# A change to a kernel

A Trainium2 kernel in raw Bass. Each change is traced through the code before it is run; then its result is given, and at the end why.

## The inputs

The reference program's inputs, by name, type and shape:

~~~text
x: float32 [32, 128, 128]
ctx_2048: float32 [32, 77, 256]
mask_BxS2_if0: int32 [32, 77]
g_xattn: float32 [2]
g_ffn: float32 [2]
L0_xattn_Wq: float32 [128, 1024]
L0_xattn_Wkv: float32 [256, 2048]
L0_xattn_null_kv: float32 [2, 64]
L0_xattn_Wout: float32 [1024, 128]
L0_xattn_ln_scale: float32 [128]
L0_xattn_ln_bias: float32 [128]
L0_ffn_w1: float32 [512, 128]
L0_ffn_conv_w: float32 [512, 1, 3]
L0_ffn_conv_b: float32 [512]
L0_ffn_w2: float32 [128, 512]
L1_xattn_W_in: float32 [128, 128]
L1_xattn_b_in: float32 [128]
L1_xattn_g_res: float32 [128]
L1_xattn_g_init: float32 [256]
L1_ffn_Wg: float32 [128, 8]
L1_ffn_W1: float32 [8, 128, 512]
L1_ffn_b1: float32 [8, 512]
L1_ffn_W2: float32 [8, 512, 128]
L1_ffn_b2: float32 [8, 128]
~~~

## The kernel

This version passes the check below. Parts that the changes do not touch are left out, as marked.

~~~python
from contextlib import ExitStack
import numpy as np
import concourse.bass as bass
from concourse import mybir
F32 = mybir.dt.float32
F32R = mybir.dt.float32r
BF16 = mybir.dt.bfloat16
I32 = mybir.dt.int32
U32 = mybir.dt.uint32
ALU = mybir.AluOpType
ACT = mybir.ActivationFunctionType
AX = mybir.AxisListType
MAGIC = 1.5 * 2.0**23
LN_EPS = 1e-5
XATTN_EPS = 1e-6
QUANT_FLOOR = 1e-5
PATCH_CLIP = 65536.0
def need(eng, sem, count):
    if isinstance(count, int) and count <= 0:
        return
    eng.wait_ge(sem, count)
def chain(eng, sem, count):
    done = [0]
    def link(ins, wait=need):
        done[0] += 1
        ins.then_inc(sem, 1)
        wait(eng, sem, count + done[0])
    return link
def build(nc, a, out):
    B, S, D = a["x"].shape
    J, C = a["ctx_2048"].shape[1:]
    INNER = a["L0_xattn_Wq"].shape[1]
    DH = a["L0_xattn_null_kv"].shape[1]
    H = INNER // DH
    F = a["L0_ffn_w1"].shape[0]
    E = a["L1_ffn_Wg"].shape[1]
    FF = a["L1_ffn_W1"].shape[2]
    assert S == 128 and D == 128 and C == 256 and DH == 64 and B % 4 == 0
    GB = 4
    NG = B // GB
    QH = H // 4
    JN = J + 1
    CC = C // 128
    FC = F // 128
    FFC = FF // 128
    SCALE = DH**-0.5
    CAP = B * S + 128
    TILES = 2 * B * S // 128 + E
    PADS = 2 * E
    DX = D + 1
    POWERS = 12
    CT_LAST = 4 * (NG - 2) + 3 + 8 + 1
# ... lines 53 to 57 left out
    with ctx:
        def sb(name, shape, dtype=F32):
            return ctx.enter_context(nc.sbuf_tensor(name, shape, dtype))
        def sem(name):
            return ctx.enter_context(nc.semaphore(name))
        x_res = sb("x_res", [128, B, D])
        G = sb("G", [128, 2, GB, H, JN])
# ... lines 65 to 76 left out
        before = sb("before", [128, 128], BF16)
# ... lines 78 to 108 left out
        V = sb("V", [JN, 2, H, DH + 1])
# ... lines 110 to 128 left out
        pick = sb("pick", [J, S])
        xs = sb("xs", [128, 2, 2, DX])
        result_row = sb("result_row", [128, B, 2])
        xsT = sb("xsT", [128, S])
# ... lines 133 to 153 left out
        row_f = sb("row_f", [128, 2])
        row_out = sb("row_out", [128, 4, 1], U32)
        pad_row = sb("pad_row", [1, E], I32)
        tile_no = sb("tile_no", [1, TILES])
        tile_at = sb("tile_at", [1, 2, TILES], I32)
        n_rows = sb("n_rows", [1, 4, E])
        best_all = sb("best_all", [128, B, 2])
# ... lines 161 to 163 left out
        def part(n):
            taken[0] += n
            assert taken[0] <= 2 * GB * H * JN
            return flat[:, taken[0] - n:taken[0]]
        wq = part(INNER)
        wk = part(CC * INNER).rearrange("p (c n) -> p c n", c=CC)
# ... lines 170 to 177 left out
        b2r = flat[:, 2 * E * FF:2 * E * FF + E * D].rearrange("p (e d) -> p e d", e=E)
        eW2 = flat[:, E * FF:2 * E * FF].rearrange("p (e c d) -> p e c d", e=E, c=FFC)
        wv = ffn[:, :, :].rearrange("p (c a) n -> p c (a n)", c=CC)
        eq = attnT[:, :, :, :].rearrange("p a c s -> p (a c s)")[:, 0:16 * J].bitcast(BF16).rearrange(
# ... lines 182 to 195 left out
        with ExitStack() as first:
            def weights(name, shape):
                return first.enter_context(nc.sbuf_tensor(name, shape, F32R))
# ... lines 199 to 201 left out
        eb1 = sb("eb1", [128, E, FF])
        xt = sb("xt", [128, 4, DX])
        xtT = sb("xtT", [128, 2, 128])
        hb = sb("hb", [128, 2, FF])
        hbT = sb("hbT", [128, 2, FFC, 128])
        ye = sb("ye", [128, 4, D])
        pads = sb("pads", [128, PADS, DX])
        yg = pads[:, :, :].rearrange("p t d -> p (t d)")[:, 0:4 * GB * D].rearrange("p (i b k d) -> p i b k d", i=2, b=GB, k=2)
        bank = [ctx.enter_context(nc.psum_tensor(f"bank{i}", [128, 512], F32)) for i in range(8)]
        SC, PT, AV, YH, GC, VO, T1, T2 = bank
        edge_d = nc.dram_tensor("edge_d", (B, S), F32, kind="Internal").ap()
        xe_d = nc.dram_tensor("xe_d", (E * CAP + 128 * E, DX), F32, kind="Internal").ap()
        ye_d = nc.dram_tensor("ye_d", (2 * B * S + 128 * PADS, D), F32, kind="Internal").ap()
        plug_d = nc.dram_tensor("plug_d", (B, S), BF16, kind="Internal").ap()
        ld_names = ["wq", "wk", "x0", "x1", "wv", "wout", "len", "small", "row", "edge", "plug_st", "plug", "moe"]
        ld = {n: sem(f"loaded_{n}") for n in ld_names}
        ld_rows = [sem(f"loaded_rows{i}") for i in range(2)]
        ld_patch = [sem(f"loaded_patch{i}") for i in range(2)]
        prep_pe = sem("prep_pe")
        prep_act = sem("prep_act")
        prep_dve = sem("prep_dve")
        prep_pool = sem("prep_pool")
        prep_chain = sem("prep_chain")
        prep_split = sem("prep_split")
        edge_ready = sem("edge_ready")
        plug_ready = sem("plug_ready")
        wsum_ready = sem("wsum_ready")
        wtap_ready = sem("wtap_ready")
        w2t_ready = sem("w2t_ready")
        gates_ready = sem("gates_ready")
        shift_ready = sem("shift_ready")
        main_ready = sem("main_ready")
        names = """s_done pT_done av_done oT_done G_done V_done xT_done conv_done qT_done w2_done hT_done
            T3_done L1_done T4_done gate_done dep_done cT_done y_done
            exp_ready oT_ready pT_ready G_ready xThi_ready T3_ready cThi_ready hT_ready tanh_ready qT_ready xsT_ready
            norm_ready sub_ready V_ready h1_ready h3_ready xTlo_ready cTlo_ready pick_ready conv_ready z_ready
            xq_ready x3_ready x4_ready xs_ready hp_ready dep_ready gate_taken y_taken x2_ready
            st1 st2 st3 st4 sty stc rs1 rs2 rs3 rs4 rsy rsc q_ready xb_ready cv_ready
            c_soft c_norm c_y c_st c_h2 c_conv c_gate c_pool1 c_pool2 c_pool3 c_pool4 c_pooly c_poolc
            g_exp stored c_moe moe_sum mask_ready pos_done pos_taken row_ready so_far_ready c_row
            scattered0 scattered1 n_done rows_known tiles_known padded xt_in0 xt_in1 xt_in2 xt_in3 xT_out xT_in
            h_out hb_in hbT_out hbT_in y_out ye_in ye_st0 ye_st1 ye_st2 ye_st3 pads_ready id_ready out_id got0 got1""".split()
        m = {n: sem(n) for n in names}
        raw_sem = [sem(f"raw_{n}") for n in ("y", "x", "x2", "x3", "x4", "c")]
        def valid(b, n=B):
            return not isinstance(b, int) or 0 <= b < n
        def apart(eng, sem, count):
            if isinstance(count, int) and count <= 0:
                return
            if not isinstance(count, int):
                at = counts[eng.engine]
                eng.reg_mov(at, count)
                count = at
            eng.wait_ge(main_ready, 1)
            eng.wait_ge(sem, count)
        def upto(n, last):
            return min(n, last) if isinstance(n, int) else n
        def back(b, q, k, d):
            return b + (q - d) // 4, (q - d) % 4, (k + (q - d) // 4) % 4
        def program(eng, slot):
            def group(g):
                for j in range(16):
                    slot(g, j // 4, j % 4, 4 * g + j // 4, 16 * g + j)
            for g in (-2, -1, 0, 1):
                group(g)
            with eng.Fori(2, NG - 1) as g:
                group(g)
            for g in (NG - 1, NG):
                group(g)
        counts = {e.engine: e.alloc_register(f"count_{i}") for i, e in enumerate((nc.vector, nc.gpsimd))}
        block = ctx.enter_context(nc.Block())
        SMALL = 17
        LEN_LOADS = 4
        NULL_LOADS = 4
        @block.sync
        def _(sp):
            kv = a["L0_xattn_Wkv"].rearrange("(c p) n -> p c n", p=128)
            sp.dma_start(rows[:, 0, :], a["ctx_2048"][0]).then_inc(ld_rows[0], 16)
            sp.dma_start(wq, a["L0_xattn_Wq"]).then_inc(ld["wq"], 16)
            sp.dma_start(wk, kv[:, :, 0:INNER]).then_inc(ld["wk"], 16)
            sp.dma_start(x_res[:, 0:8, :], a["x"][0:8].rearrange("b s d -> s b d")).then_inc(ld["x0"], 16)
            sp.dma_start(wv, kv[:, :, INNER:2 * INNER]).then_inc(ld["wv"], 16)
            sp.dma_start(x_res[:, 8:B, :], a["x"][8:B].rearrange("b s d -> s b d")).then_inc(ld["x1"], 16)
            sp.dma_start(w_out[:, :, :], a["L0_xattn_Wout"].rearrange("(c p) n -> p c n", p=128)).then_inc(ld["wout"], 16)
            nk = a["L0_xattn_null_kv"]
            sp.wait_ge(prep_pool, 2)
            for i in range(2):
                sp.dma_start(nullk[64 * i:64 * i + 64, i:i + 1], nk[0:1, :].rearrange("o d -> d o")).then_inc(ld["small"], 16)
                sp.dma_start(V[J:JN, i, :, 0:DH], nk[1:2, :].unsqueeze(1).broadcast_to([1, H, DH])).then_inc(ld["small"], 16)
            sp.wait_ge(edge_ready, 1)
            for i in range(4):
                sp.dma_start(edge_d[:, 32 * i:32 * i + 32], edge[B * i:B * i + B, :]).then_inc(ld["edge"], 16)
            sp.wait_ge(ld["edge"], 64)
            sp.dma_start(edges[:, :], edge_d).then_inc(ld["row"], 16)
            sp.wait_ge(plug_ready, 1)
            sp.dma_start(plug_d, plug[:, :]).then_inc(ld["plug_st"], 16)
            sp.wait_ge(ld["plug_st"], 16)
            sp.dma_start(plug_rows[:, :, :], plug_d.partition_broadcast(J)).then_inc(ld["plug"], 16)
            def slot(g, k, q, b, s):
                if q == 0:
                    if not isinstance(b, int) or 0 <= b + 9 < CT_LAST:
                        need(sp, m["cT_done"], b + 8)
                        sp.dma_start(rows[:, (k + 1) % 2, :], a["ctx_2048"][(b + 9) % B]).then_inc(ld_rows[(k + 1) % 2], 16)
                    if valid(b - 1):
                        need(sp, m["hp_ready"], b - 2)
                        sp.dma_start(patch[:, (k + 1) % 2, :], a["ctx_2048"][b - 1]).then_inc(ld_patch[(k + 1) % 2], 16)
            program(sp, slot)
            for i in range(2):
                sp.wait_ge(ld_rows[i], 16 * ((CT_LAST + 2 - i) // 2))
            sp.wait_ge(m["s_done"], 4 * B)
            sp.dma_start(eW1, a["L1_ffn_W1"].rearrange("e p f -> p e f")).then_inc(ld["moe"], 16)
            sp.dma_start(eW2, a["L1_ffn_W2"].rearrange("e (c p) d -> p e c d", p=128)).then_inc(ld["moe"], 16)
            sp.dma_start(b2r, a["L1_ffn_b2"].partition_broadcast(128)).then_inc(ld["moe"], 16)
            sp.wait_ge(m["G_done"], 16 * NG)
            sp.dma_start(eb1[:, :, :], a["L1_ffn_b1"].partition_broadcast(128)).then_inc(ld["moe"], 16)
            for i in range(2):
                sp.wait_ge(m[f"scattered{i}"], 16 * B)
            sp.wait_ge(m["pads_ready"], 2)
            sp.dma_start(xe_d[E * CAP:E * CAP + 128 * E, :].rearrange("(t p) d -> p t d", p=128), pads[:, E:PADS, :])\
                .then_inc(m["padded"], 16)
            sp.wait_ge(m["rows_known"], 1)
            for e in range(E):
                at = sp.value_load(pad_row[0:1, e:e + 1], min_val=0, max_val=E * CAP - 128)
                sp.dma_start(xe_d[bass.ds(at, 128), :], pads[:, e, :]).then_inc(m["padded"], 16)
            sp.wait_ge(m["tiles_known"], 1)
            sp.wait_ge(m["padded"], 16 * (E + 1))
            def load_tile(u, j):
                at = sp.value_load(tile_at[0:1, 0, bass.ds(4 * u + j, 1)], min_val=0, max_val=E * CAP + 128 * (E - 1))
                sp.dma_start(xt[:, j, :], xe_d[bass.ds(at, 128), :]).then_inc(m[f"xt_in{j}"], 16)
            for j in range(4):
                load_tile(0, j)
            with sp.Fori(1, TILES // 4) as u:
                for j in range(4):
                    sp.wait_ge(m["xT_out"], 4 * u - 3 + j)
                    sp.wait_ge(m["out_id"], 4 * u - 3 + j)
                    load_tile(u, j)
            out_v = out.rearrange("(t b) s d -> t s b d", b=GB)
            with sp.Fori(0, NG) as t:
                sp.wait_ge(m["moe_sum"], 2 * GB * (t + 1))
                sp.dma_start(out_v[t], x_res[:, bass.ds(GB * t, GB), :]).then_inc(m["stored"], 16)
            sp.wait_ge(m["stored"], 16 * NG)
        @block.gpsimd
        def _(pool):
# ... lines 345 to 380 left out
            def rstd(b, var, root, ready, sem_c, src, eps, stat):
                apart(pool, stat, b + 1)
                step = chain(pool, sem_c, b)
                step(pool.tensor_scalar(var[:, :], src, eps, None, ALU.add))
                pool.tensor_tensor(root[:, :], var[:, :], half[0:root.shape[0], :], ALU.pow).then_inc(ready, 1)
            def slot(g, k, q, b, s):
# ... lines 387 to 398 left out
                        pool.tensor_tensor(xb[:, :], x_res[:, b - 1, :], ln_shift[:, :], ALU.add)\
                            .then_inc(m["xb_ready"], 1)
                    if valid(b + 2):
                        grp = g + (k + 2) // 4
                        kk = (k + 2) % 4
                        need(pool, m["cThi_ready"], b + 3)
                        need(pool, m["cTlo_ready"], b + 3)
                        need(pool, m["V_done"], 4 * (b + 1))
                        for to, of in ((ctxv_hi, ctxT_hi), (ctxv_lo, ctxT_lo)):
                            pool.tensor_copy(to[:, k % 2, :, :], of[:, grp % 2, :, kk * J:kk * J + J].bitcast(F32))\
                                .then_inc(m["cv_ready"], 1)
                if q == 2:
                    if valid(b - 2):
                        need(pool, m["stc"], b - 1)
                        step = chain(pool, m["c_poolc"], 3 * (b - 2))
                        step(pool.tensor_tensor(msc[:, 0:1], mvc[:, 0:1], mvc[:, 0:1], ALU.mult))
                        step(pool.tensor_tensor(msc[:, 1:2], msc[:, 0:1], mvc[:, 1:2], ALU.add), apart)
                        step(pool.tensor_scalar(msc[:, 0:1], msc[:, 1:2], LN_EPS, None, ALU.add))
                        pool.tensor_tensor(rc[:, :], msc[:, 0:1], half[0:J, :], ALU.pow).then_inc(m["rsc"], 1)
                    if valid(b - 3):
                        apart(pool, m["st3"], b - 2)
                        step = chain(pool, m["c_pool3"], 5 * (b - 3))
                        step(pool.tensor_scalar(var3[:, :], mv3[:, 1:2], LN_EPS, None, ALU.add))
                        step(pool.tensor_tensor(ratio3[:, 0:1], var3[:, :], half[:, :], ALU.pow))
                        step(pool.tensor_tensor(ratio3[:, 1:2], ratio3[:, 0:1], ratio3[:, 0:1], ALU.mult), apart)
                        step(pool.tensor_scalar(ratio3[:, 2:3], ratio3[:, 1:2], mv3[:, 1:2], LN_EPS, ALU.mult, ALU.add))
                        step(pool.tensor_tensor(var3[:, :], ratio3[:, 2:3], half[:, :], ALU.pow))
                        pool.tensor_tensor(r3[:, :], var3[:, :], ratio3[:, 0:1], ALU.mult).then_inc(m["rs3"], 1)
                if q == 3 and valid(b - 4):
                    apart(pool, m["id_ready"], b - 3)
                    apart(pool, m["row_ready"], b - 3)
                    for i in range(2):
                        pool.indirect_dma_start(xe_d, bass.IndirectOffsetOnAxis(ap=row_now[:, k % 2, i:i + 1], axis=0),
                                                xs[:, k % 2, i, :], None).then_inc(m[f"scattered{k % 2}"], 16)
                if q == 3 and valid(b - 2):
                    apart(pool, m["z_ready"], b - 1)
                    need(pool, m["qT_done"], b - 2)
                    pool.tensor_scalar(q3[:, :], z3, -MAGIC, None, ALU.add).then_inc(m["q_ready"], 1)
            pool.wait_ge(ld["x0"], 16)
            pool.wait_ge(ld["x1"], 16)
            pool.wait_ge(shift_ready, 1)
            program(pool, slot)
            pool.wait_ge(m["V_done"], 4 * B)
            pool.wait_ge(m["G_done"], 16 * NG)
            pool.memset(pads[:, :, :], 0.0).then_inc(m["pads_ready"], 1)
            pool.wait_ge(m["pads_ready"], 1)
            pool.iota(pads[:, :, D], pattern=[[128, PADS]], base=2 * B * S, channel_multiplier=1,
                      allow_small_or_imprecise_dtypes=True).then_inc(m["pads_ready"], 1)
            def put(u, j):
                i = 4 * u + j
                apart(pool, m[f"xt_in{j}"], 16 * (u + 1))
                apart(pool, m[f"ye_st{j}"], 16 * u)
                pool.tensor_copy(row_out[:, j, :], xt[:, j, D:DX]).then_inc(m["out_id"], 1)
                apart(pool, m["ye_in"], i + 1)
                apart(pool, m["out_id"], i + 1)
                pool.indirect_dma_start(ye_d, bass.IndirectOffsetOnAxis(ap=row_out[:, j, :], axis=0), ye[:, j, :], None)\
                    .then_inc(m[f"ye_st{j}"], 16)
            for j in range(4):
                put(0, j)
            with pool.Fori(1, TILES // 4) as u:
                for j in range(4):
                    put(u, j)
            for j in range(4):
                pool.wait_ge(m[f"ye_st{j}"], 16 * (TILES // 4))
        JOBS = 21
        A_JOBS = range(6, 14)
        TAP_JOBS = range(17, 20)
        def a_job(n):
            r = (n - 6) % 4
            return (n - 6) // 4, 8 * (r // 2) + r % 2
        def low_parts(n):
            return sum(j in A_JOBS or j in TAP_JOBS for j in range(n))
        @block.tensor
        def _(pe):
            for n in range(JOBS):
                b8 = bank[n % 8]
                need(pe, prep_act, n - 7)
                need(pe, prep_dve, low_parts(max(n - 7, 0)))
                if n < 2:
                    if n == 0:
                        pe.wait_ge(prep_pool, 17)
                        pe.wait_ge(ld["wq"], 16)
                    for i in range(4):
                        mm = pe.transpose(b8[:, 128 * i:128 * i + 128], wq[:, 128 * (4 * n + i):128 * (4 * n + i) + 128], ident[:, :])
                elif n < 6:
                    if n == 2:
                        pe.wait_ge(ld["wk"], 16)
                    for i in range(4):
                        h2_, c = 2 * (n - 2) + i // 2, i % 2
                        mm = pe.transpose(b8[:, 128 * i:128 * i + 128], wk[:, c, 128 * h2_:128 * h2_ + 128], ident[:, :])
                elif n < 14:
                    if n == 6:
                        pe.wait_ge(prep_act, 6)
                    c, h0 = a_job(n)
                    r = 64 * (h0 % 2)
                    for i in range(4):
                        h = h0 + 2 * i
                        mm = pe.matmul(b8[:, 128 * i:128 * i + 128], wkT[r:r + 64, h // 2, 128 * c:128 * c + 128],
                                       wqT[r:r + 64, h // 2, :], start=True, stop=True)
                elif n == 14:
                    pe.wait_ge(ld["small"], 16 * SMALL)
                    for i in range(H // 2):
                        mm = pe.matmul(b8[:, 2 * i:2 * i + 2], wqT[:, i, :], nullk[:, :], start=True, stop=True)
# ... lines 502 to 506 left out
                elif n < 20:
                    if n == 17:
                        pe.wait_ge(wtap_ready, 3 * FC)
                    for i in range(FC):
                        mm = pe.transpose(b8[:, 128 * i:128 * i + 128], wtap[:, i, n - 17, :], ident[:, :])
                else:
                    pe.wait_ge(w2t_ready, 1)
                    for i in range(FC):
# ... lines 515 to 522 left out
            def split3(o, w_hi, w_lo, x_hi, x_lo, first, last):
                pe.matmul(o, w_lo, x_hi, start=first, stop=False)
                pe.matmul(o, w_hi, x_lo, start=False, stop=False)
                return pe.matmul(o, w_hi, x_hi, start=False, stop=last)
            def slot(g, k, q, b, s):
                if q == 3 and valid(b - 4):
# ... lines 529 to 609 left out
                if q == 1:
                    if valid(b - 4):
                        need(pe, m["xsT_ready"], b - 3)
                        pe.matmul(T2[:, 0:E], xsT[:, :], w_gate[:, :], start=True, stop=True).then_inc(m["gate_done"], 1)
                    if not isinstance(b, int) or 0 <= b + 8 < CT_LAST:
                        need(pe, ld_rows[k % 2], 16 * (2 * g + (k + 8) // 2 + 1))
                        need(pe, m["y_taken"], b - 1)
                        need(pe, m["hT_ready"], b + 1)
                        need(pe, m["cThi_ready"], b + 8)
                        need(pe, m["cTlo_ready"], b + 8)
                        for c in range(CC):
                            mm = pe.transpose(YH[:, J * c:J * c + J], rows[:, k % 2, 128 * c:128 * c + 128], ident[0:J, 0:J])
                        mm.then_inc(m["cT_done"], 1)
                if q == 2:
                    if valid(b - 2):
                        need(pe, m["xThi_ready"], b - 1)
                        need(pe, m["xTlo_ready"], b - 1)
                        for i in range(3):
                            mm = split3(T1[:, :], xqT_hi[:, i:i + S], xqT_lo[:, i:i + S], tap_hi[:, i, :], tap_lo[:, i, :],
                                        i == 0, i == 2)
                        mm.then_inc(m["conv_done"], 1)
                    if valid(b + 1):
                        need(pe, m["h1_ready"], b + 2)
                        need(pe, m["cThi_ready"], upto(b + 9, CT_LAST))
                        need(pe, m["cTlo_ready"], upto(b + 9, CT_LAST))
                        need(pe, m["y_taken"], b - 1)
                        pe.transpose(YH[:, 0:S], h1[:, :], ident[:, :]).then_inc(m["hT_done"], 1)
                    if valid(b - 3):
                        need(pe, m["h3_ready"], b - 2)
                        need(pe, m["gate_taken"], b - 3)
                        pe.transpose(T2[:, 0:S], h3[:, :], ident[:, :]).then_inc(m["T3_done"], 1)
                if q == 3 and valid(b - 1):
                    need(pe, m["oT_ready"], 4 * b)
                    need(pe, m["hT_ready"], upto(b + 2, B))
                    need(pe, m["y_taken"], b - 1)
                    for i in range(INNER // 128):
                        mm = pe.matmul(YH[:, 0:D], attnT[:, (k + 1) % 2, i, :], w_out[:, i, :],
                                       start=(i == 0), stop=(i == INNER // 128 - 1))
                    mm.then_inc(m["y_done"], 1)
                if valid(s - 3, 4 * B):
                    t = s - 3
                    bt, qt, kt = back(b, q, k, 3)
                    need(pe, m["norm_ready"], t + 1)
                    need(pe, m["oT_ready"], t)
                    need(pe, m["V_ready"], upto(s + 5, 4 * B))
                    for i in range(2):
                        mm = pe.transpose(VO[:, 256 + 128 * i:384 + 128 * i], attn[:, qt % 2, 128 * i:128 * i + 128], ident[:, :])
                    mm.then_inc(m["oT_done"], 1)
            program(pe, slot)
            pe.wait_ge(m["so_far_ready"], B)
            pe.wait_ge(m["pos_taken"], B)
            pe.matmul(AV[:, 264:264 + E], ones_bf[:, :], so_far[:, :], start=True, stop=True).then_inc(m["n_done"], 1)
            pe.wait_ge(ld["moe"], 64)
            pe.wait_ge(m["tiles_known"], 1)
            def transpose_rows(i, j):
                pe.wait_ge(m[f"xt_in{j % 4}"], 4 * (i - j % 4) + 16)
                need(pe, m["xT_in"], i - 1)
                pe.transpose(bank[j % 2][:, 0:128], xt[:, j % 4, 0:D], ident[:, :]).then_inc(m["xT_out"], 1)
            def tile(i, j, n=TILES):
                def expert(lag):
                    return pe.value_load(tile_at[0:1, 1, bass.ds(i - lag, 1)] if not isinstance(i, int)
                                         else tile_at[0:1, 1, i - lag:i - lag + 1], min_val=0, max_val=E - 1)
                if valid(i, n):
                    e = expert(0)
                    pe.wait_ge(m["xT_in"], i + 1)
                    need(pe, m["hb_in"], i - 1)
                    pe.matmul(bank[2 + j % 2][:, :], xtT[:, j % 2, :], eW1[:, e, :], start=True, stop=True)\
                        .then_inc(m["h_out"], 1)
                if valid(i + 1, n):
                    transpose_rows(i + 1, j + 1)
                if valid(i - 2, n):
                    w = eW2[:, expert(2), :, :]
                    pe.wait_ge(m["hbT_in"], i - 1)
                    need(pe, m["ye_in"], i - 3)
                    for c in range(FFC):
                        mm = pe.matmul(bank[6 + j % 2][:, 0:D], hbT[:, j % 2, c, :], w[:, c, :], start=(c == 0), stop=(c == FFC - 1))
                    mm.then_inc(m["y_out"], 1)
                if valid(i - 1, n):
                    pe.wait_ge(m["hb_in"], i)
                    need(pe, m["hbT_in"], i - 2)
                    for c in range(FFC):
                        mm = pe.transpose(bank[4 + (j + 1) % 2][:, 128 * c:128 * c + 128], hb[:, (j + 1) % 2, 128 * c:128 * c + 128], ident[:, :])
                    mm.then_inc(m["hbT_out"], 1)
            transpose_rows(0, 0)
            for j in range(4):
                tile(j, j)
            with pe.Fori(1, TILES // 4 - 1) as u:
                for j in range(4):
                    tile(4 * u + j, j)
            for j in range(6):
                tile(TILES - 4 + j, j)
        @block.scalar
        def _(act):
            for i in range(LEN_LOADS):
                act.dma_start(len_i[B * i:B * i + B, :], a["mask_BxS2_if0"]).then_inc(ld["len"], 16)
            n = NULL_LOADS
            for dst, src in (
                (w1, a["L0_ffn_w1"].rearrange("(c p) d -> p c d", p=128)),
                (w2, a["L0_ffn_w2"]),
                (gates[:, 0:2], a["g_xattn"].partition_broadcast(128)),
                (gates[:, 2:4], a["g_ffn"].partition_broadcast(128)),
                (w_in, a["L1_xattn_W_in"]),
                (w_gate[:, :], a["L1_ffn_Wg"]),
                (tap_gain[:, :, :], a["L0_ffn_conv_w"].rearrange("(c p) o t -> p c (o t)", p=128)),
                (conv_b[:, :], a["L0_ffn_conv_b"].partition_broadcast(128)),
                (ln_gain[:, :], a["L0_xattn_ln_scale"].partition_broadcast(128)),
                (ln_shift[:, :], a["L0_xattn_ln_bias"].partition_broadcast(128)),
                (b_in[:, :], a["L1_xattn_b_in"].partition_broadcast(J)),
                (g_init[:, :], a["L1_xattn_g_init"][0:D].partition_broadcast(J)),
                (g_res[:, :], a["L1_xattn_g_res"].rearrange("(p o) -> p o", o=1)),
            ):
                act.dma_start(dst, src).then_inc(ld["small"], 16)
                n += 1
            assert n == SMALL
            act.wait_ge(ld["small"], 16 * SMALL)
            act.activation(gates[:, :], gates[:, :], ACT.Tanh).then_inc(gates_ready, 1)
            for n in range(JOBS):
                b8 = bank[n % 8]
                act.wait_ge(prep_pe, n + 1)
                if n < 2:
                    ins = act.activation(wqT[:, 4 * n:4 * n + 4, :].rearrange("p h d -> p (h d)"), b8[:, :], ACT.Copy, scale=SCALE)
                elif n < 6:
# ... lines 732 to 741 left out
                elif n < 20:
                    ins = act.activation(tap_hi[:, n - 17, :], b8[:, :], ACT.Copy)
                else:
                    ins = act.activation(w2q[:, :, :].rearrange("p c d -> p (c d)"), b8[:, 0:256].bitcast(BF16), ACT.Copy)
                ins.then_inc(prep_act, 1)
# ... lines 747 to 750 left out
            def slot(g, k, q, b, s):
# ... lines 752 to 791 left out
                if valid(g + 1, NG):
# ... lines 793 to 796 left out
                    act.activation(G[:, (g + 1) % 2, :, h, 0:J], GC[:, 0:GB * J].rearrange("p (b j) -> p b j", b=GB), ACT.Copy)\
                        .then_inc(m["G_ready"], 1)
                if q == 1 and (not isinstance(b, int) or 0 <= b + 8 < CT_LAST):
                    need(act, m["cT_done"], b + 9)
                    need(act, m["G_done"], 16 * (g + 1))
# ... lines 802 to 816 left out
            def tile(i, j, n=TILES):
                if valid(i, n):
                    act.wait_ge(m["xT_out"], i + 1)
                    need(act, m["h_out"], i - 1)
                    act.activation(xtT[:, j % 2, :], bank[j % 2][:, 0:128], ACT.Copy).then_inc(m["xT_in"], 1)
                if valid(i - 2, n):
                    act.wait_ge(m["hbT_out"], i - 1)
                    need(act, m["y_out"], i - 3)
                    act.activation(hbT[:, j % 2, :, :].rearrange("p c t -> p (c t)"), bank[4 + j % 2][:, :], ACT.Relu)\
                        .then_inc(m["hbT_in"], 1)
# ... lines 827 to 833 left out
            for j in range(4):
                act.wait_ge(m[f"ye_st{j}"], 16 * (TILES // 4))
            y_v = ye_d[0:2 * B * S, :].rearrange("(t b p k) d -> t p b k d", b=GB, p=S, k=2)
            for i in range(2):
                act.dma_start(yg[:, i, :, :, :], y_v[i]).then_inc(m[f"got{i}"], 16)
            with act.Fori(1, NG // 2) as u:
                for i in range(2):
                    act.wait_ge(m["moe_sum"], 2 * GB * (2 * u + i - 1))
                    act.dma_start(yg[:, i, :, :, :], y_v[2 * u + i]).then_inc(m[f"got{i}"], 16)
        @block.vector
        def _(dve):
            step = chain(dve, prep_chain, 0)
# ... lines 846 to 896 left out
            def stats(b, src, raw, mv, ready, written=None):
                if written:
                    apart(dve, written, b + 1)
                dve.bn_stats(raw[:, :], src).then_inc(ready[0], 1)
                apart(dve, ready[0], b + 1)
                dve.bn_aggr(mv[:, :], raw[:, :]).then_inc(ready[1], 1)
            def norm_by(dst, src, mv, root):
                return dve.tensor_scalar(dst, src, mv[:, 0:1], root[:, 0:1], ALU.subtract, ALU.mult)
            def slot(g, k, q, b, s):
                if q == 0 and valid(b - 2):
# ... lines 907 to 948 left out
                if q == 1:
# ... lines 950 to 959 left out
                    if valid(b - 2):
                        apart(dve, ld_patch[k % 2], 16 * (2 * g + (k - 2) // 2 + 1))
                        dve.bn_stats(rawc[:, :], patch[:, k % 2, :]).then_inc(raw_sem[5], 1)
                        apart(dve, raw_sem[5], b - 1)
                        dve.bn_aggr(mvc[:, :], rawc[:, :]).then_inc(m["stc"], 1)
                        need(dve, m["rs2"], b - 1)
# ... lines 966 to 972 left out
                        dve.tensor_scalar(xq[:, :], z2[:, :], -MAGIC, qs2[:, 1:2], ALU.add, ALU.mult).then_inc(m["xq_ready"], 1)
                    if not isinstance(b, int) or 0 <= b + 8 < CT_LAST:
                        need(dve, m["cThi_ready"], b + 9)
                        dve.tensor_tensor(ctxT_lo[:, g % 2, :, k * J:k * J + J], YH[:, 0:CC * J].rearrange("p (c j) -> p c j", c=CC),
                                          ctxT_hi[:, g % 2, :, k * J:k * J + J].bitcast(F32), ALU.subtract).then_inc(m["cTlo_ready"], 1)
                if q == 2:
# ... lines 979 to 982 left out
                    if valid(b - 4):
                        apart(dve, m["gate_done"], b - 3)
                        dve.max(best[:, :], T2[:, 0:E]).then_inc(m["c_gate"], 1)
                        apart(dve, m["c_gate"], 3 * (b - 4) + 1)
                        dve.max_index(best_at[:, :], best[:, :], T2[:, 0:E]).then_inc(m["gate_taken"], 1)
                        dve.tensor_copy(best_all[:, b - 4, :], best[:, 0:2]).then_inc(m["c_gate"], 1)
# ... lines 989 to 1009 left out
                if q == 3:
                    if valid(b - 4):
# ... lines 1012 to 1018 left out
                        dve.tensor_reduce(row_f[:, :], row_pick[:, :, :], AX.X, ALU.add).then_inc(m["c_row"], 1)
                        apart(dve, m["c_row"], 3 * (b - 4) + 3)
                        dve.tensor_copy(row_now[:, k % 2, :], row_f[:, :]).then_inc(m["row_ready"], 1)
                    if valid(b - 3):
# ... lines 1023 to 1026 left out
                    if valid(b - 2):
                        need(dve, m["dep_done"], b - 1)
                        need(dve, m["L1_done"], b - 2)
                        dve.tensor_tensor(dep[:, :], T1[0:J, 0:D], b_in[:, :], ALU.add).then_inc(m["dep_ready"], 1)
                        need(dve, m["tanh_ready"], b - 1)
                        need(dve, m["q_ready"], b - 2)
                        step = chain(dve, m["c_conv"], 5 * (b - 2))
                        step(dve.scalar_tensor_tensor(act2, tanh_c, 1.0, conv, ALU.add, ALU.mult))
                        step(dve.tensor_reduce(qs3[:, 0:1], act2, AX.X, ALU.max, apply_absolute_value=True))
                        step(dve.tensor_scalar(qs3[:, 1:2], qs3[:, 0:1], 2 * QUANT_FLOOR, 1.0 / 127.0, ALU.max, ALU.mult))
                        step(dve.reciprocal(qs3[:, 2:3], qs3[:, 1:2]))
                        dve.tensor_scalar(z3, act2, qs3[:, 2:3], MAGIC, ALU.mult, ALU.add).then_inc(m["z_ready"], 1)
                        dve.tensor_scalar(back3[:, k % 2:k % 2 + 1], qs3[:, 1:2], w2_gain[:, :], None, ALU.mult)\
                            .then_inc(m["c_conv"], 1)
            program(dve, slot)
            n = [0]
            def row(ins):
                n[0] += 1
                ins.then_inc(m["c_moe"], 1)
                dve.wait_ge(m["c_moe"], n[0])
            row(dve.tensor_tensor(gp[:, 0, :], best_all[:, :, 1], best_all[:, :, 0], ALU.subtract))
            count, up, tiles, ends = (n_rows[:, i, :] for i in range(4))
            dve.wait_ge(m["n_done"], 1)
            row(dve.tensor_copy(count, AV[0:1, 264:264 + E]))
            dve.tensor_tensor(pad_row[:, :], n_rows[0:1, 0, :], first_row[0:1, :], ALU.add).then_inc(m["rows_known"], 1)
            row(dve.tensor_scalar(up, count, 1.0 / 128, 63.5 / 128, ALU.mult, ALU.add))
            row(dve.tensor_scalar(tiles, up, MAGIC, None, ALU.add))
            row(dve.tensor_scalar(tiles, tiles, -MAGIC, None, ALU.add))
            row(dve.tensor_tensor_scan(ends, tiles, zero_row[0:1, 0:E], 0.0, ALU.add, ALU.add))
            dve.wait_ge(m["q_ready"], B)
            dve.wait_ge(m["G_done"], 16 * NG)
            dve.wait_ge(m["V_done"], 4 * B)
            no_of = tile_no[:, :].unsqueeze(2).broadcast_to([1, TILES, E])
            row(dve.tensor_tensor(at_most, n_rows[0:1, 3, :].unsqueeze(1).broadcast_to([1, TILES, E]), no_of, ALU.is_le))
            row(dve.tensor_reduce(tile_f[:, 0, :], at_most, AX.X, ALU.add))
            row(dve.tensor_tensor(at_most_n, at_most, n_rows[0:1, 2, :].unsqueeze(1).broadcast_to([1, TILES, E]), ALU.mult))
            row(dve.tensor_reduce(tile_f[:, 1, :], at_most_n, AX.X, ALU.add))
            row(dve.tensor_tensor(tile_f[:, 2, :], tile_no[:, :], tile_f[:, 1, :], ALU.subtract))
            row(dve.tensor_scalar(tile_f[:, 3, :], tile_f[:, 0, :], float(CAP), None, ALU.mult))
            row(dve.scalar_tensor_tensor(tile_f[:, 4, :], tile_f[:, 2, :], 128.0, tile_f[:, 3, :], ALU.mult, ALU.add))
            row(dve.tensor_copy(tile_at[:, 0, :], tile_f[:, 4, :]))
            dve.tensor_scalar(tile_at[:, 1, :], tile_f[:, 0, :], float(E - 1), None, ALU.min).then_inc(m["tiles_known"], 1)
            dve.wait_ge(m["tiles_known"], 1)
            dve.wait_ge(m["g_exp"], 1)
            row(dve.tensor_scalar(gp[:, 2, :], gp[:, 1, :], 1.0, None, ALU.add))
            row(dve.reciprocal(gp[:, 3, :], gp[:, 2, :]))
            row(dve.tensor_scalar(gp[:, 3, :], gp[:, 3, :], gates[:, 3:4], None, ALU.mult))
            row(dve.tensor_tensor(gp[:, 4, :], gp[:, 1, :], gp[:, 3, :], ALU.mult))
            dve.wait_ge(ld["moe"], 64)
            def tile(i, j, n=TILES):
                def expert(lag):
                    return dve.value_load(tile_at[0:1, 1, bass.ds(i - lag, 1)] if not isinstance(i, int)
                                          else tile_at[0:1, 1, i - lag:i - lag + 1], min_val=0, max_val=E - 1)
                if valid(i, n):
                    e = expert(0)
                    dve.wait_ge(m["h_out"], i + 1)
                    need(dve, m["hbT_out"], i - 1)
                    dve.tensor_tensor(hb[:, j % 2, :], bank[2 + j % 2][:, :], eb1[:, e, :], ALU.add).then_inc(m["hb_in"], 1)
                if valid(i - 2, n):
                    e = expert(2)
                    dve.wait_ge(m["y_out"], i - 1)
                    if not isinstance(i, int) or i >= 6:
                        dve.wait_ge(m[f"ye_st{(j + 2) % 4}"], 4 * (i - 2 - (j + 2) % 4) if isinstance(i, int) else 4 * (i - j) + (-16 + 16 * (j // 2)))
                    dve.tensor_tensor(ye[:, (j + 2) % 4, :], bank[6 + j % 2][:, 0:D], b2r[:, e, :], ALU.add).then_inc(m["ye_in"], 1)
            for j in range(8):
                tile(j, j)
            with dve.Fori(2, TILES // 4) as u:
                for j in range(4):
                    tile(4 * u + j, j)
            for j in range(2):
                tile(TILES + j, j)
            def add(u, i):
                t = 2 * u + i
                dve.wait_ge(m[f"got{i}"], 16 * (u + 1))
                for kk in range(2):
                    for jb in range(GB):
                        x_at = x_res[:, GB * t + jb, :]
                        dve.scalar_tensor_tensor(x_at, yg[:, i, jb, kk, :], gp[:, 3 + kk, bass.ds(GB * t + jb, 1)],
                                                 x_at, ALU.mult, ALU.add).then_inc(m["moe_sum"], 1)
                    dve.wait_ge(m["moe_sum"], 2 * GB * t + GB * (kk + 1))
            with dve.Fori(0, NG // 2) as u:
                for i in range(2):
                    add(u, i)
_INS = ["x", "ctx_2048", "mask_BxS2_if0", "g_xattn", "g_ffn", "L0_xattn_Wq", "L0_xattn_Wkv", "L0_xattn_null_kv",
        "L0_xattn_Wout", "L0_xattn_ln_scale", "L0_xattn_ln_bias", "L0_ffn_w1", "L0_ffn_conv_w", "L0_ffn_conv_b",
        "L0_ffn_w2", "L1_xattn_W_in", "L1_xattn_b_in", "L1_xattn_g_res", "L1_xattn_g_init", "L1_ffn_Wg", "L1_ffn_W1",
        "L1_ffn_b1", "L1_ffn_W2", "L1_ffn_b2"]
def kernel(**inputs):
    import concourse.bacc as bacc
    from concourse.bass_utils import run_bass_kernel_spmd
    nc = bacc.Bacc("TRN2", target_bir_lowering=False, num_devices=1)
    arrays, handles = {}, {}
    for name in _INS:
        arr = np.ascontiguousarray(inputs[name])
        arrays[name] = arr
        handles[name] = nc.dram_tensor(name, arr.shape, mybir.dt.from_np(arr.dtype), kind="ExternalInput").ap()
    out = nc.dram_tensor("out", arrays["x"].shape, F32, kind="ExternalOutput").ap()
    build(nc, handles, out)
    r = run_bass_kernel_spmd(nc, [arrays], core_ids=[0])
    return r.results[0]["out"]
~~~

## The check

Each version is built for the chip and then run in the instruction-level simulator with its race detector on. The run must end, and the outputs must be finite and agree with the reference within bounds. A version can fail by a data race, a semaphore race, a deadlock, NaN or inf, wrong values, a read of memory that it has not written, or a refusal by the build. The simulator fills memory that was never written with NaN and refuses most reads of bytes that still belong to an earlier tile.

## Change 1, to the kernel above

~~~diff
--- before.py
+++ after.py
@@ -254,6 +254,13 @@
                 count = at
             eng.wait_ge(main_ready, 1)
             eng.wait_ge(sem, count)
+        def expert(eng, i, j):
+            at = tile_at[0:1, 1, i:i + 1] if isinstance(i, int) else tile_at[0:1, 1, bass.ds(i, 1)]
+            e = eng.value_load(at, min_val=0, max_val=E - 1)
+            eng.reg_mov(experts[eng.engine][j % 4], e)
+            return e
+        def expert_before(eng, j):
+            return eng.snap(experts[eng.engine][(j - 2) % 4], min_val=0, max_val=E - 1)
         def upto(n, last):
             return min(n, last) if isinstance(n, int) else n
         def back(b, q, k, d):
@@ -269,6 +276,8 @@
             for g in (NG - 1, NG):
                 group(g)
         counts = {e.engine: e.alloc_register(f"count_{i}") for i, e in enumerate((nc.vector, nc.gpsimd))}
+        experts = {e.engine: [e.alloc_register(f"expert_{i}_{j}") for j in range(4)]
+                   for i, e in enumerate((nc.vector, nc.tensor))}
         block = ctx.enter_context(nc.Block())
         SMALL = 17
         LEN_LOADS = 4
@@ -446,9 +455,6 @@
                       allow_small_or_imprecise_dtypes=True).then_inc(m["pads_ready"], 1)
             def put(u, j):
                 i = 4 * u + j
-                apart(pool, m[f"xt_in{j}"], 16 * (u + 1))
-                apart(pool, m[f"ye_st{j}"], 16 * u)
-                pool.tensor_copy(row_out[:, j, :], xt[:, j, D:DX]).then_inc(m["out_id"], 1)
                 apart(pool, m["ye_in"], i + 1)
                 apart(pool, m["out_id"], i + 1)
                 pool.indirect_dma_start(ye_d, bass.IndirectOffsetOnAxis(ap=row_out[:, j, :], axis=0), ye[:, j, :], None)\
@@ -666,11 +672,8 @@
                 need(pe, m["xT_in"], i - 1)
                 pe.transpose(bank[j % 2][:, 0:128], xt[:, j % 4, 0:D], ident[:, :]).then_inc(m["xT_out"], 1)
             def tile(i, j, n=TILES):
-                def expert(lag):
-                    return pe.value_load(tile_at[0:1, 1, bass.ds(i - lag, 1)] if not isinstance(i, int)
-                                         else tile_at[0:1, 1, i - lag:i - lag + 1], min_val=0, max_val=E - 1)
                 if valid(i, n):
-                    e = expert(0)
+                    e = expert(pe, i, j)
                     pe.wait_ge(m["xT_in"], i + 1)
                     need(pe, m["hb_in"], i - 1)
                     pe.matmul(bank[2 + j % 2][:, :], xtT[:, j % 2, :], eW1[:, e, :], start=True, stop=True)\
@@ -678,7 +681,7 @@
                 if valid(i + 1, n):
                     transpose_rows(i + 1, j + 1)
                 if valid(i - 2, n):
-                    w = eW2[:, expert(2), :, :]
+                    w = eW2[:, expert_before(pe, j), :, :]
                     pe.wait_ge(m["hbT_in"], i - 1)
                     need(pe, m["ye_in"], i - 3)
                     for c in range(FFC):
@@ -1074,16 +1077,15 @@
             row(dve.tensor_tensor(gp[:, 4, :], gp[:, 1, :], gp[:, 3, :], ALU.mult))
             dve.wait_ge(ld["moe"], 64)
             def tile(i, j, n=TILES):
-                def expert(lag):
-                    return dve.value_load(tile_at[0:1, 1, bass.ds(i - lag, 1)] if not isinstance(i, int)
-                                          else tile_at[0:1, 1, i - lag:i - lag + 1], min_val=0, max_val=E - 1)
                 if valid(i, n):
-                    e = expert(0)
+                    e = expert(dve, i, j)
+                    need(dve, m[f"ye_st{j % 4}"], 4 * (i - j % 4))
+                    dve.tensor_copy(row_out[:, j % 4, :], xt[:, j % 4, D:DX]).then_inc(m["out_id"], 1)
                     dve.wait_ge(m["h_out"], i + 1)
                     need(dve, m["hbT_out"], i - 1)
                     dve.tensor_tensor(hb[:, j % 2, :], bank[2 + j % 2][:, :], eb1[:, e, :], ALU.add).then_inc(m["hb_in"], 1)
                 if valid(i - 2, n):
-                    e = expert(2)
+                    e = expert_before(dve, j)
                     dve.wait_ge(m["y_out"], i - 1)
                     if not isinstance(i, int) or i >= 6:
                         dve.wait_ge(m[f"ye_st{(j + 2) % 4}"], 4 * (i - 2 - (j + 2) % 4) if isinstance(i, int) else 4 * (i - j) + (-16 + 16 * (j // 2)))
~~~

### Trace

1. Diff, in order.
 - New helpers `expert` and `expert_before`: load an expert number from `tile_at`, keep it in a register, and read it back two tiles later.
 - New registers `experts`, four each for vector and tensor.
 - `put` on gpsimd loses three lines: the wait on `xt_in{j}`, the wait on `ye_st{j}`, and the `tensor_copy` into `row_out` that increments `out_id`.
 - `tile` on tensor uses the helpers; its matmuls and banks are unchanged.
 - `tile` on vector uses the helpers and gains a `need` on `ye_st`, a `tensor_copy` from `xt[:, j % 4, D:DX]` into `row_out`, and the `out_id` increment.

2. Does each kept register hold the right tile's expert? Tile i stores into slot `j % 4` and reads slot `(j - 2) % 4`.
 - On tensor, the first trips are j=0..3. At j=2 slot 0 is read, which holds tile 0; at j=3 slot 1 holds tile 1.
 - In the loop at j=0 the tile is 4u, and slot 2 was last set by tile 4u-2. At j=2 slot 0 was set by tile 4u in the same trip.
 - In the tail, i=TILES-4+4=TILES uses slot 2, set at j=2 by TILES-2. i=TILES+1 uses slot 3, set by TILES-1.
 - On vector, `range(8)`, the loop from 2 and the tail j=0,1 give the same mapping. Tile i always writes slot i mod 4 and looks back by two, so no slot is overwritten early.
 - `snap` is what turns a register into a value, and it is taken anew at each call. The indices hold.

3. Is `tile_at` written before the loads? Vector waits for `tiles_known` at 1 itself, and tensor has `pe.wait_ge(m["tiles_known"], 1)` before `transpose_rows(0, 0)`. Both cover row 1, whose write carries that increment. Closed.

4. Is the new vector operand legal? It is a `[128,1]` F32 SBUF source and a `[128,1]` U32 SBUF destination. The Trainium skill gives VectorE copy and cast in SBUF. Row numbers must be exact below 2^24, and the ids are of the order of 2*B*S plus pads. Nothing objectionable shows.

5. `row_out` reuse: can vector overwrite row slot j while the earlier scatter still reads it?
 - The new line is `need(dve, m[f"ye_st{j % 4}"], 4 * (i - j % 4))`.
 - For i=0..3 the count is 0 and no wait is made; the slot is new.
 - For i=4 (j=4) the count is 4*(4-0)=16, one finished scatter on slot 0. For i=7 it is 4*(7-3)=16 on slot 3. In the loop at u=2, j=1 it is 4*(9-1)=32, two scatters on slot 1.
 - Only slot j's scatters increment that semaphore, 16 each, and the next one cannot be issued until `out_id` rises. The count is exact, and the reuse is ordered.

6. Does that wait create a cycle? Scatter i-4 needs `ye_in` at i-3, that is, vector's `ye` write for tile i-4, made in `tile(i-2)`. It also needs `out_id` at i-3, made in `tile(i-4)`. Both precede `tile(i)` on vector. SP's reload waits on `xT_out` and `out_id` at 4u-3+j, where tile 4(u-1)+j has been copied, and vector's copy does not depend on the reload it frees. No cycle appears.

7. `xt` reuse: SP waits for `out_id` at 4u-3+j before `load_tile(u, j)`, so the copy of tile 4(u-1)+j is complete. The write-after-read side holds with vector as the incrementer.

8. `xt` read: what orders the load of tile i before vector's copy of it? The removed gpsimd line was `apart(pool, m[f"xt_in{j}"], 16 * (u + 1))`. The vector lines before the new copy in `tile(0, 0)` are the `value_load`, a `need` with count 0, and earlier `dve.wait_ge(ld["moe"], 64)`, `g_exp` and `tiles_known`.
 - SP starts `load_tile(0, 0)` only after its own waits on `tiles_known` and `padded` at 16*(E+1). The load increments `xt_in0`.
 - `ld["moe"]` counts the weight loads, issued before these row loads, so it says nothing about `xt`.
 - Hence at i=0 the DMA write of `xt[:, 0, :]` and vector's read of `xt[:, 0, D:DX]` have no edge between them.

9. Could `h_out` supply the edge through tensor? `dve.wait_ge(m["h_out"], i + 1)` stands after the copy, so it comes too late for tile i. Tile i-1 waited for `h_out` at i, the matmul of tile i-1. Tensor runs that matmul before `transpose_rows(i, ...)`, which is where `xt_in` for tile i is awaited. So earlier `h_out` values do not imply it.
 - In `tile(i-1)`, `hbT_out` was awaited at i-2, the transpose of `hb` for tile i-3, and `y_out` at i-2, the product for tile i-3. On tensor, `xt` transposes reach only i-1 by those points.
 - `ye_st` at 16u covers the scatter of i-4, and gpsimd no longer waits on `xt_in` at all.
 - Middle trip u=2, j=0, i=8: the load of tile 8 was released by `xT_out` and `out_id` at 5, but its completion, `xt_in0` at 48, is awaited only by tensor. The last tile is the same.

10. How does this show? At i=0 the DMA is issued after `tiles_known` and takes about 2 µs of fixed cost by the Trainium skill's DMA page, while vector has four tiny row operations to do before the copy. The read may well see bytes from before the load. Those bytes may be NaN or leftover data, since `xt` is allocated after the `first` stack closes, and a bad row number could then reach the scatter. All of that is a consequence of the same missing edge.

11. Weighing: registers, `row_out`, `ye_st`, reloads and legality close. The read of `xt` on vector without a wait on `xt_in` is unordered for every tile and on every schedule, and it involves DMA writes against an engine read of the same SBUF bytes. The race detector should meet it at the first tile, ahead of wrong row numbers or an unwritten read. The forecast is a data race.

Verdict before the run: it fails with a data race (chance of passing: 4 in 100).

### Result

The version read memory that it had not written, or went out of bounds.

~~~text
RuntimeError: Attempt to read data for sbuf tensor xt (id: 134) accessed memory that's potentially conflicting with
  - A_lo (line 198, 
~~~

## Trying a fix

Step 8 found this fault: the copy into `row_out` reads `xt` with no wait on `xt_in`. Thus `xt` (id 134) still holds bytes of `A_lo` (line 198); the message is cut after that. Only vector's own wait before its copy covers every tile.

~~~diff
--- before.py
+++ after.py
@@ -1081,4 +1081,5 @@
                     e = expert(dve, i, j)
                     need(dve, m[f"ye_st{j % 4}"], 4 * (i - j % 4))
+                    dve.wait_ge(m[f"xt_in{j % 4}"], 4 * (i - j % 4) + 16)
                     dve.tensor_copy(row_out[:, j % 4, :], xt[:, j % 4, D:DX]).then_inc(m["out_id"], 1)
                     dve.wait_ge(m["h_out"], i + 1)
~~~

Tile 0 waits for 16 on `xt_in0`, tile 4 for 32, and a loop tile for 16u+16, the counts that tensor uses. The next load into a slot waits for `out_id` from this copy, so no later increment can race with the wait. That load needs only tile i-4 transposed and copied, so no cycle appears. The remaining risk is a second fault in the kept registers or the scatter order, which the early stop hid; both trace as sound. Chance of passing: 88 in 100.

The patched version passed the check.

The pass confirms that the missing wait was the fault and shows no second one; the patched version was not run on a chip. The patch cures it and gives up no part of the change. "Only vector's own wait before its copy covers every tile" is false: the copy could instead stand below `dve.wait_ge(m["h_out"], i + 1)`, whose count follows tensor's wait on `xt_in` for tile i.

## Why change 1 failed

The rule is that a read on one engine needs an edge from the load's completion. Before the change, gpsimd's `apart(pool, m[f"xt_in{j}"], 16 * (u + 1))` gave it. A chip could be harmed too: by the Trainium skill's DMA page data has landed only at the full increment, and stale row numbers could drive the scatter (not run).

The trace in hindsight. Step 8 found the cause; step 11 chose the wrong report, saying the race detector "should meet it at the first tile, ahead of wrong row numbers or an unwritten read". That order was assumed. Step 10 had already noted that `xt` is allocated after the `first` stack closes and that the load pays a fixed cost of about 2 µs while vector has little to do. An early read there meets bytes of an earlier tensor, which the check's own text refuses. Step 10's "leftover data" was the nearer guess than NaN.

Step 9 is wrong that "`xt` transposes reach only i-1 by those points": tensor's `tile(i-1)` runs `transpose_rows(i, ...)`, with its wait on `xt_in`, before the product of tile i-3 that raises `y_out` to i-2, and vector waits for that count in its own `tile(i-1)`. From i=3 on, `y_out` therefore does order the copy after the load, so only tiles 0, 1 and 2 are unordered. In step 9's middle trip and last tile only tensor waits on `xt_in`, as the step says, but the copy is ordered all the same, through `y_out`. Step 11's "unordered for every tile and on every schedule" is false. In the patched version the new wait is thus needed for the first three tiles and repeats an order already held for the rest.

To carry over. When a read is moved to another engine and its wait on a load is dropped, check what orders the read after the load on every trip, the first ones included; if the buffer reuses a freed tensor's space, the early read may be reported as a read of another tensor's bytes instead of a race.
